# A change to a kernel

A Trainium2 kernel in raw Bass. Each change is traced through the code before it is run; then its result is given, and at the end why.

## The inputs

From the reference program:

~~~python
kernel_name = 'mk_vit_tower_d1_tok_img512_r4_b00faf'
~~~

The reference program's inputs, by name, type and shape:

~~~text
x: float32 [128, 2, 104, 104]
L0_tok_gamma: float32 [10, 104, 104]
L0_tok_beta: float32 [10, 104, 104]
L0_tok_W: float32 [128, 10, 8, 8]
L0_tok_b: float32 [128]
L0_attn_Wq: float32 [128, 128]
L0_attn_bq: float32 [128]
L0_attn_Wv: float32 [128, 128]
L0_attn_bv: float32 [128]
L0_attn_hyperplanes: float32 [17, 5]
L0_ffn_ln1_g: float32 [128]
L0_ffn_ln1_b: float32 [128]
L0_ffn_Wq: float32 [128, 128]
L0_ffn_bq: float32 [128]
L0_ffn_Wk: float32 [128, 128]
L0_ffn_bk: float32 [128]
L0_ffn_Wv: float32 [128, 128]
L0_ffn_bv: float32 [128]
L0_ffn_Wo: float32 [128, 128]
L0_ffn_bo: float32 [128]
L0_ffn_gate_W: float32 [128, 8]
L0_ffn_gate_b: float32 [8]
L0_ffn_W1: float32 [8, 128, 512]
L0_ffn_b1: float32 [8, 512]
L0_ffn_W2: float32 [8, 512, 128]
L0_ffn_b2: float32 [8, 128]
~~~

## The kernel

This version passes the check below. Parts that the changes do not touch are left out, as marked.

~~~python
from contextlib import ExitStack
import concourse.bass as bass
import numpy as np
from concourse import mybir
F32 = mybir.dt.float32
BF16 = mybir.dt.bfloat16
I32 = mybir.dt.int32
U32 = mybir.dt.uint32
ALU = mybir.AluOpType
ACT = mybir.ActivationFunctionType
AX = mybir.AxisListType
IMG, CH, SIDE, HP, PATCH = 128, 2, 104, 4, 8
GRID = SIDE // PATCH
T = GRID * GRID
NBLK = GRID + 1
E = 128
H, D = 8, 16
SRC = 5
PAIRS = IMG // 2
N2 = 2 * T
TP = 192
REM = T - 128
NT = IMG * T
TILES = NT // 128
NE, FF = 8, 512
# ... lines 26 to 34 left out
def after(eng, sem, value):
    if isinstance(value, int) and value <= 0:
        return
    eng.wait_ge(sem, value)
# ... lines 39 to 41 left out
def rsqrt(nc, eng, sem, before, v, y, t, bits):
    ops = nc.vector
    done = 0
    def link(ins):
# ... lines 46 to 48 left out
        eng.wait_ge(sem, before + done)
# ... lines 50 to 56 left out
def hold(pool, passed):
    pool.sem_inc(passed, 1)
class Names:
    def __init__(self, nc, ctx, stage):
        self.nc, self.ctx, self.stage, self.sems = nc, ctx, stage, {}
    def sem(self, name):
        if name not in self.sems:
            self.sems[name] = self.ctx.enter_context(self.nc.semaphore(f"{self.stage}_{name}"))
        return self.sems[name]
    def clear(self):
        with self.nc.Block() as block:
            @block.gpsimd
            def _(pool):
                for s in self.sems.values():
                    pool.sem_clear(s)
    def sb(self, name, shape, dt=F32):
        return self.ctx.enter_context(self.nc.sbuf_tensor(f"{self.stage}_{name}", shape, dt))
    def ps(self, name, shape, dt=F32):
        return self.ctx.enter_context(self.nc.psum_tensor(f"{self.stage}_{name}", shape, dt))
def patch_tokens(nc, hT, ident, ximg, xblk, xpatch, gam, bet, wtok, btok):
# ... lines 77 to 82 left out
    NQ = len(STARTS)
    NG = GRID * NQ
    NX, NB, NR, NBL, NPT = 3, 6, 2, 4, 3
    EARLY = 2 * NQ
    EV = 3
    AD = 5
    with ExitStack() as ctx:
        n = Names(nc, ctx, "tok")
        sem = n.sem
        gam_sb = n.sb("gam", [128, SRC, T])
        bet_sb = n.sb("bet", [128, SRC, T])
        w_sb = n.sb("w", [128, SRC, E])
# ... lines 95 to 100 left out
        bits = n.sb("bits", [128, 1], I32)
# ... lines 102 to 104 left out
        blk = [n.sb(f"blk{r}", [128, NBLK, IMG]) for r in range(NBL)]
        pat = [n.sb(f"pat{r}", [128, GRID, IMG]) for r in range(NPT)]
        xg = [n.sb(f"xg{r}", [128, SRC, 4 * IMG]) for r in range(NX)]
        cor = [n.sb(f"cor{r}", [128, 4, IMG]) for r in range(NR)]
        psg = n.ps("psg", [128, 512])
        psm = n.ps("psm", [128, 512])
        pst = [n.ps(f"pst{k}", [128, 512]) for k in range(NB)]
        xi = hT[:, :].rearrange("p (c k) -> p c k", c=NCH)
        hv = hT[:, :].rearrange("p (b t) -> p b t", t=T)
# ... lines 114 to 127 stand in the diff
            else:
# ... lines 129 to 137 stand in the diff
        with nc.Block() as block:
            @block.sync
            def _(sp):
                def load(i):
                    last = (i - 2) * NQ
# ... lines 143 to 148 stand in the diff
                sp.dma_start(blk[0][:], xblk[:, 0]).then_inc(sem("blk_first"), 16)
                load(0)
                sp.dma_start(w_sb[:], wtok).then_inc(sem("w"), 16)
# ... lines 152 to 154 left out
                for i in range(2, GRID):
                    load(i)
            @block.tensor
            def _(pe):
# ... lines 159 to 168 stand in the diff
                pe.wait_ge(sem("gam"), 16)
                pe.wait_ge(sem("w"), 16)
                for g in range(NB):
                    group(g)
                pe.wait_ge(sem("bet"), 32)
                for k, x in enumerate((gam_sb, bet_sb)):
                    for s in range(SRC):
                        last = nc.tensor.matmul(psg[:, k * T:(k + 1) * T], w_sb[:, s, :], x[:, s, :], start=s == 0,
                                                stop=s == SRC - 1)
                last.then_inc(sem("gb"), 1)
                pe.wait_ge(sem("wide"), 2)
                for k in range(2):
                    last = nc.tensor.matmul(psm[:, k * 128:(k + 1) * 128], wide[:, k, :], ident[:], start=True, stop=True)
                last.then_inc(sem("turned"), 1)
                for g in range(NB, NG):
                    group(g)
            @block.scalar
            def _(act):
                for c in range(NCH):
                    act.dma_start(xi[:, c, :], ximg[:, c, :]).then_inc(sem(f"x{c}"), 16)
                act.wait_ge(sem("pilot"), 1)
                for c in range(NCH):
                    act.wait_ge(sem(f"x{c}"), 16)
# ... lines 192 to 198 stand in the diff
                        t = i * GRID + j0 + j
                        last = nc.scalar.activation(cor[g % NR][:, j, :], mrb[:], ACT.Identity, bias=bT[:, t:t + 1],
                                                    scale=ngT[:, t:t + 1])
                    last.then_inc(sem("cor"), 1)
            @block.gpsimd
            def _(pool):
                def add(g):
                    i, j0, m = where(g)
# ... lines 207 to 210 left out
                                            ALU.add).then_inc(sem("add"), 1)
                pool.wait_ge(sem("gam"), 16)
                for k in range(NG + AD):
                    if k < NG and on_pool(k):
                        scale(pool, nc.gpsimd, k, "by_pool")
# ... lines 216 to 218 left out
            def _(dve):
# ... lines 220 to 262 left out
                rsqrt(nc, dve, sem("rsqrt"), 0, st[:, 8:9], st[:, 9:10], st[:, 11:12], bits[:])
# ... lines 264 to 273 left out
                def evac(g):
                    i, j0, m = where(g)
# ... lines 276 to 287 left out
    def __init__(self, i, number, it=None):
        self.i, self.number, self.it = i, number, it
    def mod(self, d, r):
        return (self.number + d) % r
# ... lines 292 to 297 left out
    def has(self, d):
        return self.it is not None or 0 <= self.number + d < PAIRS
# ... lines 300 to 310 left out
def until(eng, sem, value, total):
    if isinstance(value, int):
        value = min(value, total)
    after(eng, sem, value)
def lsh_attention(nc, hT, ident, a, drams):
    scale = 1.0 / float(np.sqrt(E))
    den_dram, rec_dram, max_dram, std_dram = drams
    VC = 13
    with ExitStack() as ctx:
        n = Names(nc, ctx, "lsh")
        sem = n.sem
        wq, sel = n.sb("wq", [128, 2, 128]), n.sb("sel", [128, 2, E])
        wv, hyp = n.sb("wv", [128, E]), n.sb("hyp", [128, 128])
        col = n.sb("col", [128, 8])
        mean_w = n.sb("mean_w", [128, 128])
        rest_one = n.sb("rest_one", [128, 2, 4])
        below = n.sb("below", [128, 1])
        cent = [n.sb(f"cent{p}", [128, N2]) for p in range(2)]
        sqr = n.sb("sqr", [128, N2])
        vrow = n.sb("vrow", [1, N2])
        vc, var, vneg, rstd, nwt, half3 = (n.sb(x, [N2 // VC, VC]) for x in ("vc", "var", "vneg", "rstd", "nwt", "half3"))
        nbits = n.sb("nbits", [N2 // VC, VC], I32)
        rsb = [n.sb(f"rsb{p}", [128, N2]) for p in range(2)]
# ... lines 334 to 340 stand in the diff
        nmb = [n.sb(f"nmb{im}", [128, 3, 4, T]) for im in range(2)]
        vm = [n.sb(f"vm{p}", [128, 2, H, 32]) for p in range(2)]
        vr = [n.sb(f"vr{p}", [128, 2, 2, 4, 32]) for p in range(2)]
        osb = [n.sb(f"osb{p}", [128, 2, N2]) for p in range(2)]
# ... lines 345 to 353 stand in the diff
            return ap.rearrange("p (i t) -> p i t", t=T)
        def h_of(p):
            return hT[:, bass.ds(p * N2, N2)]
        with nc.Block() as block:
            @block.sync
            def _(sp):
                loads = ((wq, a["lsh_wq"]), (sel, a["lsh_sel"]), (wv, a["lsh_wv"]), (hyp, a["lsh_hyp"]),
                         (col, a["lsh_cols"]), (mean_w, a["mean_w"]), (rest_one, a["rest_one"]))
# ... lines 362 to 365 left out
            def _(dve):
                cleared = (*xh, *qp, *bits, *vm, *vr, *nm, *nmb)
# ... lines 368 to 372 left out
                nc.vector.tensor_scalar(below[:], col[:, 2:3], -1.0, None, ALU.mult)
                for b in vm:
                    nc.vector.memset(b[:, :, :, D:D + 1], 1.0)
# ... lines 376 to 378 left out
        with nc.Block() as block:
            @block.sync
            def _(sp):
                def keys_max(s, d, im):
                    p = s.i + d
                    after(sp, sem("sub"), 8 * p + (4 * im - 4))
                    hold(sp, sem("pass"))
# ... lines 386 to 395 left out
                def store_max(s, im):
                    p = s.i + 1
                    sp.wait_ge(sem("nmT"), 2 * p + (im + 1))
                    hold(sp, sem("pass"))
                    after(sp, sem(f"nmb{im}"), 48 * p)
                    sp.dma_start(max_dram[im].rearrange("g j t -> (g j) t"), nmT[im][:]).then_inc(sem("m_st"), 16)
                def step(s):
                    i = s.i
                    if s.has(3):
                        p = s.mod(3, 2)
                        sp.wait_ge(sem("rs"), (i + 4) * NEWTON_OPS)
                        hold(sp, sem("pass"))
                        after(sp, sem(f"rsb{p}"), 16 * s.half(3))
                        sp.dma_start(std_dram[p, 0:N2].rearrange("(r c) -> r c", c=VC), rstd[:]).then_inc(sem("std_st"), 16)
                    if s.has(-2):
                        p = s.mod(-2, 2)
                        sp.wait_ge(sem("rec_st"), 16 * (i - 1))
                        hold(sp, sem("pass"))
                        after(sp, sem("att"), i - 3)
                        for g in range(2):
                            sp.dma_start(rbc[p][64 * g:64 * g + 64, :], rec_dram[p].rearrange(
                                "(j g o t) -> g j o t", j=4, g=2, o=1)[g].broadcast_to([4, D, N2])).then_inc(
# ... lines 418 to 420 left out
                    if s.has(3):
                        p = s.mod(3, 2)
                        sp.wait_ge(sem("std_st"), 16 * (i + 4))
                        hold(sp, sem("pass"))
                        after(sp, sem("xh"), i + 2)
                        sp.dma_start(rsb[p][:], std_dram[p, 0:N2].rearrange("(o c) -> o c", o=1).broadcast_to(
                            [128, N2])).then_inc(sem(f"rsb{p}"), 16)
                    if s.has(-1):
                        p = s.mod(-1, 2)
                        sp.wait_ge(sem("osb"), 2 * i)
                        hold(sp, sem("pass"))
                        after(sp, sem("den"), 16 * (i - 2))
                        sp.dma_start(den_dram[p].rearrange("(j c) -> j c", j=4),
                                     osb[p][D:128:32].rearrange("j g t -> j (g t)")).then_inc(sem("den_st"), 16)
                    if s.has(1):
                        store_max(s, 0)
                    if s.has(-1):
                        p = s.mod(-1, 2)
                        sp.wait_ge(sem("den_st"), 16 * i)
                        hold(sp, sem("pass"))
                        after(sp, sem("rec"), i - 1)
                        sp.dma_start(den[:], den_dram[p].rearrange("(r c) -> r c", c=26)).then_inc(sem("den"), 16)
                    if s.has(4):
                        sp.wait_ge(sem("vrow"), i + 5)
                        hold(sp, sem("pass"))
                        after(sp, sem("vread"), i + 4)
                        sp.dma_start(vc[:], vrow[:]).then_inc(sem("vc"), 16)
                    if s.has(1):
                        keys_max(s, 1, 0)
                    if s.has(-1):
                        p = s.mod(-1, 2)
                        sp.wait_ge(sem("rec"), i)
                        hold(sp, sem("pass"))
                        after(sp, sem("att"), i - 2)
                        sp.dma_start(rec_dram[p].rearrange("(r c) -> r c", c=26), rec[:]).then_inc(sem("rec_st"), 16)
                    if s.has(1):
                        store_max(s, 1)
                steps(sp, LEAD, LAG, LOOP0, step)
# ... lines 459 to 495 stand in the diff
                            mm(ps_o[32 * j:32 * j + 32, g * T:(g + 1) * T], vm[par][:, im, 4 * g + j, :],
                               p[:, j, g * T:(g + 1) * T], start=True, stop=False)
                        for j in range(4):
                            last = mm(ps_o[32 * j:32 * j + 32, g * T:(g + 1) * T], vr[par][:, im, g, j, :],
# ... lines 500 to 602 stand in the diff
            @block.scalar
            def _(act):
                fn = nc.scalar.activation
                def exponentials(s, d, im, x):
                    i, p = s.i + d, scr[s.mod(d, 2)][im]
                    act.wait_ge(sem("sub"), 8 * i + (4 * im + 2 * x + 2))
                    fn(p[:, 2 * x:2 * x + 2, :], p[:, 2 * x:2 * x + 2, :], ACT.Exp,
                       scale=scale).then_inc(sem("exp"), 1)
                def with_bias(s):
                    p, q = s.i + 2, qp[s.mod(2, 3)]
# ... lines 613 to 625 stand in the diff
                    fn(sqr[:], cent[s.mod(4, 2)][:], ACT.Square).then_inc(sem("sq"), 1)
# ... lines 627 to 633 stand in the diff
                    if im == 0:
                        after(act, sem("num"), c - 1)
                        after(act, sem("den_st"), 16 * (c - 1))
                    fn(o[:, :, im * T:(im + 1) * T], two(ps_o[:, 0:N2]), ACT.Copy).then_inc(sem("osb"), 1)
                def v_copy(s):
# ... lines 639 to 695 stand in the diff
                    after(dve, sem("mT"), 2 * p + (im - 1))
                    nc.vector.tensor_reduce(
                        nm[im][:, :, 0:4].rearrange("p x j -> p j x"),
                        scr[s.mod(1, 2)][im][:, :, :].rearrange("p j (x t) -> p j x t", t=T), AX.X, ALU.max,
                        negate=True).then_inc(sem("max"), 1)
                def max_rows(s, im):
# ... lines 702 to 717 stand in the diff
                                                ALU.is_ge, ALU.subtract).then_inc(sem("bits"), 1)
                def normal(s):
                    p = s.mod(3, 2)
                    dve.wait_ge(sem(f"rsb{p}"), 16 * (s.half(3) + 1))
                    dve.wait_ge(sem("cent"), s.i + 4)
                    after(dve, sem("v"), s.i + 1)
                    nc.vector.tensor_tensor(xh[s.mod(3, 3)][:, :, 0:T], two(cent[p][:]), two(rsb[p][:]),
                                            ALU.mult).then_inc(sem("xh"), 1)
                def guess(s):
# ... lines 727 to 730 left out
                    nc.vector.tensor_scalar(var[:], vc[:], EPS_LN, None, ALU.add).then_inc(sem("vread"), 1)
                    dve.wait_ge(sem("vread"), nth + 1)
                    nc.vector.tensor_scalar(nbits[:], var[:].bitcast(I32), 1, None,
                                            ALU.arith_shift_right).then_inc(sem("seed"), 1)
                    dve.wait_ge(sem("seed"), 3 * nth + 1)
                    nc.vector.tensor_scalar(vneg[:], var[:], -0.5, None, ALU.mult).then_inc(sem("seed"), 1)
                    nc.vector.tensor_scalar(rstd[:].bitcast(I32), nbits[:], -1.0, RSQRT_MAGIC, ALU.mult,
                                            ALU.add).then_inc(sem("seed"), 1)
                def divide(s):
# ... lines 740 to 743 left out
                    nc.vector.tensor_tensor(att[p][:], rbc[p][:], g1[:, 0:N2], ALU.mult).then_inc(sem("att"), 1)
                def reciprocals(s):
                    dve.wait_ge(sem("den"), 16 * s.i)
# ... lines 747 to 767 stand in the diff
                        reciprocals(s)
                    if s.has(-2):
                        divide(s)
# ... lines 771 to 774 left out
            def _(pool):
                def less_max(s, im, x):
                    i, p = s.i, scr[s.mod(0, 2)][im]
# ... lines 778 to 791 left out
                def residual(s):
                    c, p = s.i - 3, s.mod(-3, 2)
                    pool.wait_ge(sem("att"), c + 1)
                    nc.gpsimd.tensor_tensor(h_of(c), h_of(c), att[p][:], ALU.add).then_inc(sem("hnew"), 1)
# ... lines 796 to 808 left out
def ffn_attention(nc, hT, ident, a, drams, sorted_dram, run, weights):
    scale = 0.25
    den_dram, rec_dram, std_dram = drams
    VC = 13
    RV = N2 // VC
    NV = VC + 3
    BATCHES = PAIRS + 7
    WQ = 32 * 4
    EX = E + NE
# ... lines 818 to 821 left out
    with ExitStack() as ctx:
        n = Names(nc, ctx, "att")
        sem = n.sem
        wq, wk, woT = (n.sb(x, [128, 2, WQ]) for x in ("wq", "wk", "woT"))
        wv, wo = n.sb("wv", [128, E]), n.sb("wo", [128, E])
        col = n.sb("col", [128, 8])
        mean_w, center_x = n.sb("mean_w", [128, 128]), n.sb("center_x", [128, EX])
# ... lines 829 to 832 left out
        cent = [n.sb(f"cent{p}", [128, N2]) for p in range(3)]
        sqr = n.sb("sqr", [128, N2])
        vrow = n.sb("vrow", [1, N2])
        vc, var, vneg, rstd, nwt, half3 = (n.sb(x, [128, NV]) for x in ("vc", "var", "vneg", "rstd", "nwt", "half3"))
        nbits = n.sb("nbits", [128, NV], I32)
        rsb = [n.sb(f"rsb{p}", [128, N2]) for p in range(2)]
        xh = [n.sb(f"xh{p}", [128, 2, TP]) for p in range(6)]
        qp = [n.sb(f"qp{p}", [128, 2, 2, TP]) for p in range(3)]
        kp = [n.sb(f"kp{p}", [128, 2, 2, TP]) for p in range(3)]
        vm = [n.sb(f"vm{p}", [128, 2, H, 32]) for p in range(2)]
        vr = [n.sb(f"vr{p}", [128, 2, 4, 32]) for p in range(2)]
        nmx = [n.sb(f"nmx{p}", [128, 3, 128]) for p in range(2)]
        prob = [n.sb(f"prob{im}", [128, 4, 3 * T]) for im in range(2)]
        osb = [n.sb(f"osb{p}", [128, 2, N2]) for p in range(2)]
# ... lines 847 to 857 left out
        g0, g1 = n.ps("g0", [128, 512]), n.ps("g1", [128, 512])
        ps_s = n.ps("s", [128, 4, 512])
        ps_o = n.ps("o", [128, 2, 512])
# ... lines 861 to 863 left out
        def two(ap):
            return ap.rearrange("p (i t) -> p i t", t=T)
        def h_of(p):
            return hT[:, bass.ds(p * N2, N2)]
        def groups(r):
            return ((0, 1), (2, 3)) if r % 2 == 0 else ((2, 3), (0, 1))
        with nc.Block() as block:
# ... lines 871 to 882 left out
            def _(pe):
                pe.wait_ge(sem("loaded"), 1)
                nc.tensor.matmul(g1[:, 0:1], wo[:], col[:, 4:5], start=True, stop=True).then_inc(sem("wb"), 1)
                pe.wait_ge(sem("gain"), 2)
                nc.tensor.matmul(g0[:, 0:NE], center_x[:, 0:E], ident_x[:, E:EX], start=True, stop=True)
                nc.tensor.matmul(g0[:, NE:2 * NE], bwide[:], gw[:], start=True, stop=True).then_inc(sem("cg"), 1)
# ... lines 889 to 893 left out
            def _(dve):
                dve.wait_ge(sem("loaded"), 1)
                nc.vector.tensor_copy(upper[:], bwide[:]).then_inc(sem("upper"), 1)
                nc.vector.tensor_scalar(ident_x[:, E:EX], gw[:], col[:, 6:7], None, ALU.mult).then_inc(sem("gain"), 1)
# ... lines 898 to 907 left out
                nc.vector.tensor_scalar(bwide[:], bwide[:], col[:, 7:8], None, ALU.mult).then_inc(sem("gain"), 1)
                dve.wait_ge(sem("wb"), 1)
                nc.vector.tensor_tensor(woT[:, 0, D:D + 1], g1[:, 0:1], col[:, 5:6], ALU.add).then_inc(sem("folds"), 1)
                dve.wait_ge(sem("cg"), 1)
                nc.vector.tensor_copy(center_x[:, E:EX], g0[:, 0:NE]).then_inc(sem("folds"), 1)
# ... lines 913 to 920 left out
        with nc.Block() as block:
            @block.sync
            def _(sp):
                def step(s):
# ... lines 925 to 929 left out
                    if s.has(-1):
                        p = s.mod(-1, 2)
                        sp.wait_ge(sem("osb"), i)
# ... lines 933 to 941 left out
                        sp.wait_ge(sem("vrow"), i + 5)
                        hold(sp, sem("pass"))
# ... lines 944 to 948 left out
                        hold(sp, sem("pass"))
# ... lines 950 to 954 left out
                        hold(sp, sem("pass"))
# ... lines 956 to 959 left out
                        hold(sp, sem("pass"))
                        until(sp, sem("xh"), i + 2, PAIRS)
# ... lines 962 to 974 left out
            def _(pe):
                mm = nc.tensor.matmul
                def scores(s, r):
# ... lines 978 to 982 left out
                            pe.wait_ge(sem("qe"), 2 * i + 4)
# ... lines 984 to 999 left out
                    for g in range(2):
                        for j, (w, x, rows, _) in sorted(by_group.items()):
                            at = slice(32 * j, 32 * j + rows)
                            mm(ps_s[:, j, g * T:(g + 1) * T], w[at, g, im, 0:128], x[at, g, im, 0:T],
                               start=True, stop=True)
                    for g in range(2):
                        for j, (w, x, rows, made) in sorted(by_group.items()):
                            at = slice(32 * j, 32 * j + rows)
# ... lines 1008 to 1011 left out
                def weighted(s, d, im):
                    c, par = s.i + d, s.mod(d, 2)
                    pe.wait_ge(sem("exp"), 4 * c + (2 * im + 2))
                    if im == 0:
                        pe.wait_ge(sem("ve"), c + 1)
                        after(pe, sem("osb"), c)
# ... lines 1018 to 1021 left out
                    for j in range(4):
                        for g in range(2):
                            at = slice(64 * g, 64 * g + REM)
# ... lines 1025 to 1033 left out
                        until(pe, sem("qe"), 2 * p + 4, 2 * PAIRS)
                        if s.it is None:
                            until(pe, sem("ve"), p + 1, PAIRS)
# ... lines 1037 to 1042 left out
                def mean(s):
                    until(pe, sem("ke"), 2 * s.i + 4, 2 * PAIRS)
                    if s.it is None:
                        until(pe, sem("cent"), s.i + 4, PAIRS)
                    mm(g1[:, 0:N2], mean_w[:], h_of(s.i + 4), start=True, stop=True).then_inc(sem("mean"), 1)
                def variance(s):
                    until(pe, sem("qm"), 2 * s.i + 2, 2 * PAIRS)
                    if s.it is None:
                        until(pe, sem("vrow"), s.i + 4, PAIRS)
                        until(pe, sem("ke"), 2 * s.i + 4, 2 * PAIRS)
                    pe.wait_ge(sem("sq"), s.i + 5)
                    mm(g0[:, 0:N2], mean_w[:], sqr[:], start=True, stop=True).then_inc(sem("var"), 1)
                def values(s):
                    until(pe, sem("cent"), s.i + 5, PAIRS)
                    pe.wait_ge(sem("xh"), s.i + 2)
                    x = xh[s.mod(1, 6)]
                    for im in range(2):
                        mm(g1[:, im * E:(im + 1) * E], x[:, im, 0:128], wv[:], start=True, stop=True)
                    for im in range(2):
                        for g in range(2):
                            last = mm(g1[64 * g:64 * g + 64, 2 * E + 64 * im:2 * E + 64 * im + 64], x[:, im, 128:TP],
                                      wv[:, 64 * g:64 * g + 64], start=True, stop=True)
                    last.then_inc(sem("v"), 1)
# ... lines 1066 to 1068 left out
                        pe.wait_ge(sem("xh"), s.i + 3)
                        until(pe, sem("vrow"), s.i + 5, PAIRS)
# ... lines 1071 to 1073 left out
                        until(pe, sem("ve"), s.i + 2, PAIRS)
                        if s.it is None:
                            until(pe, sem("cent"), s.i + 5, PAIRS)
                    mm((g0, g1)[g][:, 0:N2], wq[:, g, :], x, start=True, stop=True).then_inc(sem("q"), 1)
                def output(s):
                    until(pe, sem("qe"), 2 * s.i + 5, 2 * PAIRS)
# ... lines 1080 to 1117 left out
                        until(pe, sem("qe"), 2 * s.i + 6, 2 * PAIRS)
# ... lines 1119 to 1154 left out
                def exponentials(s, r):
                    i, im = s.i, r // 2
                    if r % 2 == 0:
                        after(act, sem("pv"), 2 * i + (im - 1))
                    j = groups(r)[1][0]
                    act.wait_ge(sem("b"), 4 * i + (r + 1))
                    fn(prob[im][:, j:j + 2, :], ps_s[:, j:j + 2, 0:3 * T], ACT.Exp,
                       scale=scale).then_inc(sem("exp"), 1)
                def outputs(s):
                    i, p = s.i, s.mod(-1, 2)
                    act.wait_ge(sem("pv"), 2 * i)
                    after(act, sem("oh"), i - 2)
                    after(act, sem("den_st"), 16 * (i - 2))
                    fn(osb[p][:], ps_o[:, :, 0:N2], ACT.Copy).then_inc(sem("osb"), 1)
                def square(s):
                    act.wait_ge(sem("cent"), s.i + 5)
                    after(act, sem("var"), s.i + 4)
                    fn(sqr[:], cent[s.mod(4, 3)][:], ACT.Square).then_inc(sem("sq"), 1)
                def v_row(s):
                    act.wait_ge(sem("var"), s.i + 5)
                    after(act, sem("vc"), 16 * (s.i + 4))
                    fn(vrow[:], g0[0:1, 0:N2], ACT.Copy).then_inc(sem("vrow"), 1)
                def v_copy(s):
                    i, par = s.i, s.mod(1, 2)
                    act.wait_ge(sem("v"), i + 2)
                    after(act, sem("pv"), 2 * i)
                    fn(vm[par][:, :, :, 0:D], g1[:, 0:2 * E].rearrange("p (i h d) -> p i h d", i=2, d=D), ACT.Copy)
                    fn(vr[par][:, :, :, 0:D], g1[:, 2 * E:3 * E].rearrange("p (i h d) -> p i h d", i=2, d=D),
                       ACT.Copy).then_inc(sem("ve"), 1)
# ... lines 1184 to 1235 left out
                def row_max(s, r):
                    i, im = s.i, r // 2
                    if r % 2 == 0:
                        after(dve, sem("m"), 2 * i + (im + 1))
                    j = groups(r)[0][0]
                    dve.wait_ge(sem("a"), 4 * i + (4 + r + 1))
                    nc.vector.tensor_reduce(
                        nmx[im][:, :, 32 * j + D:32 * j + D + 33:32].rearrange("p x j -> p j x"),
                        ps_s[:, j:j + 2, 0:3 * T].rearrange("p j (x t) -> p j x t", t=T),
                        AX.X, ALU.max, negate=True).then_inc(sem("max"), 1)
# ... lines 1246 to 1251 left out
                    dve.wait_ge(sem("mean"), s.i + 5)
                    after(dve, sem("sq"), s.i + 2)
                    after(dve, sem("xh"), s.i + 2)
                    nc.vector.tensor_tensor(cent[s.mod(4, 3)][:], h_of(s.i + 4), g1[:, 0:N2],
                                            ALU.subtract).then_inc(sem("cent"), 1)
# ... lines 1257 to 1275 left out
                                            ALU.mult).then_inc(sem("xh"), 1)
# ... lines 1277 to 1375 left out
                def scaled(s):
                    i, p = s.i, s.mod(-5, 3)
                    pool.wait_ge(sem("rs"), (i + 3) * NEWTON_OPS)
                    after(pool, sem(f"sent{p}"), 48 * s.third(-5))
                    nc.gpsimd.tensor_tensor(rows[p][:, :, 0:E],
                                            yl[s.mod(-5, 3)][:, 0:YW].rearrange("p (c e) -> p c e", c=3)[:, :, 0:E],
                                            rstd[:, VC:NV].rearrange("p (c o) -> p c o", o=1).broadcast_to([128, 3, E]),
                                            ALU.mult).then_inc(sem("u"), 1)
                    nc.gpsimd.tensor_copy(rows[p][:, :, 2 * E], token_no[:, bass.ds(i - 5, 1), :].rearrange(
                        "p o c -> p (o c)")).then_inc(sem("no"), 1)
# ... lines 1386 to 1391 left out
                    hold(pool, sem("pass"))
# ... lines 1393 to 1430 left out
        sem = n.sem
        lanes, col = n.sb("lanes", [128, 10, NE]), n.sb("col", [128, 8])
# ... lines 1433 to 1468 left out
                hold(pool, sem("pass"))
# ... lines 1470 to 1505 left out
        def has(s):
            return not isinstance(s, int) or 0 <= s < SLOTS
# ... lines 1508 to 1515 left out
                    hold(sp, sem("pass"))
# ... lines 1517 to 1528 left out
                    hold(pool, sem("pass"))
# ... lines 1530 to 1634 left out
        ident = ctx.enter_context(nc.sbuf_tensor("ident", [128, 128], F32))
# ... lines 1636 to 1727 left out
~~~

## The check

Each version is built for the chip and then run in the instruction-level simulator with its race detector on. The run must end, and the outputs must be finite and agree with the reference within bounds. A version can fail by a data race, a semaphore race, a deadlock, NaN or inf, wrong values, a read of memory that it has not written, or a refusal by the build. The simulator fills memory that was never written with NaN and refuses most reads of bytes that still belong to an earlier tile.

## Change 1, to the kernel above

~~~diff
--- before.py
+++ after.py
@@ -114,14 +114,14 @@
         def on_pool(g):
             return g < EARLY or g % NQ == NQ - 1
         def scaled(g, pool):
-            return sum(SRC for k in range(g) if on_pool(k) == pool)
+            return sum(SRC if pool else SRC - 1 for k in range(g) if on_pool(k) == pool)
         def where(g):
             i, q = divmod(g, NQ)
             return i, STARTS[q], WIDTHS[q]
         def tokens(g, ap):
             i, j0, m = where(g)
             return ap[:, :, i * GRID + j0:i * GRID + j0 + m]
-        def scale(eng, ops, g, made):
+        def inputs(eng, g):
             i, j0, m = where(g)
             if i == 0:
                 eng.wait_ge(sem("blk_first"), 16)
@@ -129,9 +129,14 @@
                 eng.wait_ge(sem(f"row{(i - 1) % NPT}"), 32 * ((i - 1) // NPT + 1))
             eng.wait_ge(sem(f"row{i % NPT}"), 32 * (i // NPT + 1))
             after(eng, sem("done"), g - NX + 1)
+        def scale(eng, ops, g, made):
+            inputs(eng, g)
+            i, j0, m = where(g)
             top, low = blk[i % NBL], blk[(i + 1) % NBL]
             t0 = i * GRID + j0
             for s, (x, j) in enumerate(((pat[i % NPT], j0), (low, j0), (low, j0 + 1), (top, j0), (top, j0 + 1))):
+                if s == 0 and not on_pool(g):
+                    continue
                 out = xg[g % NX][:, s, 0:m * IMG].rearrange("p (j b) -> p j b", b=IMG)
                 by = gam_sb[:, s, t0:t0 + m].rearrange("p (j o) -> p j o", o=1).broadcast_to([128, m, IMG])
                 ops.tensor_tensor(out, x[:, j:j + m, :], by, ALU.mult).then_inc(sem(made), 1)
@@ -143,6 +148,8 @@
                     after(sp, sem("by_pool"), scaled(last, True))
                     hold(sp, sem("pass"))
                     after(sp, sem("by_dve"), scaled(last, False))
+                    hold(sp, sem("pass"))
+                    after(sp, sem("by_act"), scaled(last, False) // (SRC - 1))
                     sp.dma_start(blk[(i + 1) % NBL][:], xblk[:, i + 1]).then_inc(sem(f"row{i % NPT}"), 16)
                     sp.dma_start(pat[i % NPT][:], xpatch[:, i]).then_inc(sem(f"row{i % NPT}"), 16)
                 sp.dma_start(gam_sb[:], gam).then_inc(sem("gam"), 16)
@@ -159,10 +166,13 @@
                 def group(g):
                     i, j0, m = where(g)
                     after(pe, sem("evac"), g - NB + 1)
-                    before = scaled(g, on_pool(g))
+                    before = scaled(g, on_pool(g)) - (0 if on_pool(g) else 1)
                     acc = pst[g % NB][:, 0:m * IMG]
                     for s in range(SRC):
-                        pe.wait_ge(sem("by_pool" if on_pool(g) else "by_dve"), before + s + 1)
+                        if s == 0 and not on_pool(g):
+                            pe.wait_ge(sem("by_act"), scaled(g, False) // (SRC - 1) + 1)
+                        else:
+                            pe.wait_ge(sem("by_pool" if on_pool(g) else "by_dve"), before + s + 1)
                         last = nc.tensor.matmul(acc, w_sb[:, s, :], xg[g % NX][:, s, 0:m * IMG], start=s == 0,
                                                 stop=s == SRC - 1)
                     last.then_inc(sem("done"), 1)
@@ -192,7 +202,19 @@
                     act.wait_ge(sem("rows"), max(2, 4 * c))
                     nc.scalar.activation(xi[:, c, :], xi[:, c, :], ACT.Square, bias=st[:, 4:5]).then_inc(sem("sq"), 1)
                 act.wait_ge(sem("ready"), 4)
-                for g in range(NG):
+                act.wait_ge(sem("gam"), 16)
+                for k in range(NG + EV):
+                    if k < NG and not on_pool(k):
+                        inputs(act, k)
+                        i, j0, m = where(k)
+                        for j in range(j0, j0 + m):
+                            t = i * GRID + j
+                            last = nc.scalar.activation(xg[k % NX][:, 0, (j - j0) * IMG:(j - j0 + 1) * IMG],
+                                                        pat[i % NPT][:, j, :], ACT.Copy, scale=gam_sb[:, 0, t:t + 1])
+                        last.then_inc(sem("by_act"), 1)
+                    if k < EV:
+                        continue
+                    g = k - EV
                     i, j0, m = where(g)
                     after(act, sem("add"), g - NR + 1)
                     for j in range(m):
@@ -334,7 +356,7 @@
         xh = [n.sb(f"xh{p}", [128, 2, TP]) for p in range(3)]
         qp = [n.sb(f"qp{p}", [128, 2, 2, TP]) for p in range(3)]
         bits = [n.sb(f"bits{p}", [128, 2, 2, TP], BF16) for p in range(2)]
-        fac = [n.sb(f"fac{im}", [128, 4, 3 * T], BF16) for im in range(2)]
+        fac = n.sb("fac", [128, 4, 3 * T], BF16)
         scr = [[n.sb(f"scr{p}{im}", [128, 4, 3 * T]) for im in range(2)] for p in range(2)]
         nm = [n.sb(f"nm{im}", [128, 3, 32]) for im in range(2)]
         nmT = [n.sb(f"nmT{im}", [64, T]) for im in range(2)]
@@ -345,9 +367,8 @@
         den, rec = n.sb("den", [104, 26]), n.sb("rec", [104, 26])
         rbc = [n.sb(f"rbc{p}", [128, N2]) for p in range(2)]
         att = [n.sb(f"att{p}", [128, N2]) for p in range(2)]
-        g0, g1 = n.ps("g0", [128, 512]), n.ps("g1", [128, 512])
+        g0, g1, g2 = (n.ps(x, [128, 512]) for x in ("g0", "g1", "g2"))
         ps_s = n.ps("s", [128, 4, 512])
-        ps_f = n.ps("f", [128, 512])
         ps_o = n.ps("o", [128, 512])
         LEAD, LAG, LOOP0 = 4, 3, 6
         def two(ap):
@@ -459,37 +480,31 @@
             @block.tensor
             def _(pe):
                 mm = nc.tensor.matmul
-                def scores(s, im):
-                    p, q = s.i + 1, qp[s.mod(1, 3)]
-                    pe.wait_ge(sem("qe"), 2 * p + 2)
-                    after(pe, sem("stt"), 2 * p + im)
+                def strips(x, w, sem_name):
                     for g in range(2):
                         for j in range(4):
                             at = slice(32 * j, 32 * j + 32)
-                            mm(ps_s[:, j, g * T:(g + 1) * T], q[at, g, im, 0:128], q[at, g, im, 0:T],
-                               start=True, stop=True)
+                            mm(ps_s[:, j, g * T:(g + 1) * T], x[at, g, w, 0:128], x[at, g, w, 0:T], start=True, stop=True)
                     for g in range(2):
                         for j in range(4):
                             at = slice(32 * j, 32 * j + 32)
-                            last = mm(ps_s[64 * g:64 * g + 64, j, 2 * T:3 * T], q[at, g, im, 128:TP], q[at, g, im, 0:T],
+                            last = mm(ps_s[64 * g:64 * g + 64, j, 2 * T:3 * T], x[at, g, w, 128:TP], x[at, g, w, 0:T],
                                       start=True, stop=True)
-                    last.then_inc(sem("s"), 1)
-                def buckets(s, d, im, j):
-                    p, b = s.i + d, bits[s.mod(d, 2)]
-                    at = slice(32 * j, 32 * j + 32)
+                    last.then_inc(sem(sem_name), 1)
+                def scores(s, im):
+                    pe.wait_ge(sem("fe"), 2 * s.i + (3 + im))
+                    strips(qp[s.mod(1, 3)], im, "s")
+                def buckets(s, d, im):
+                    p = s.i + d
                     pe.wait_ge(sem("bits"), 2 * p + 2)
-                    after(pe, sem("fe"), 8 * p + (4 * im + j))
-                    for g in range(2):
-                        mm(ps_f[:, g * T:(g + 1) * T], b[at, g, im, 0:128], b[at, g, im, 0:T], start=True, stop=True)
-                    for g in range(2):
-                        last = mm(ps_f[64 * g:64 * g + 64, 2 * T:3 * T], b[at, g, im, 128:TP], b[at, g, im, 0:T],
-                                  start=True, stop=True)
-                    last.then_inc(sem("f"), 1)
+                    after(pe, sem("stt"), 2 * p + im)
+                    strips(bits[s.mod(d, 2)], im, "f")
                 def weighted(s, d, im):
                     c, par = s.i + d, s.mod(d, 2)
                     pe.wait_ge(sem("exp"), 4 * c + (2 * im + 2))
                     pe.wait_ge(sem("ve"), c + 1)
                     after(pe, sem("osb"), 2 * c + im)
+                    until(pe, sem("nmT"), 2 * s.i + (2 if im else 3), 2 * PAIRS)
                     p = scr[par][im]
                     for g in range(2):
                         for j in range(4):
@@ -500,103 +515,83 @@
                                       p[:, j, 2 * T:3 * T], start=False, stop=True)
                     last.then_inc(sem("pv"), 1)
                 def maxima(s, im):
-                    p, g = s.i + 1, g0
+                    p = s.i + 1
                     pe.wait_ge(sem("max"), 2 * p + (im + 1))
-                    if im:
-                        pe.wait_ge(sem("ve"), p + 1)
-                    else:
-                        until(pe, sem("bits"), 2 * p + 3, 2 * PAIRS)
-                        if s.it is None:
-                            until(pe, sem("nmT"), 2 * s.i + 2, 2 * PAIRS)
+                    after(pe, sem("nmT"), 2 * p + im)
+                    after(pe, sem("osb"), 2 * s.i + im)
                     for x in range(2):
-                        mm(g[32 * x:32 * x + 32, 0:128], nm[im][:, x, :], ident[:], start=True, stop=True)
+                        mm(ps_o[32 * x:32 * x + 32, N2:N2 + 128], nm[im][:, x, :], ident[:], start=True, stop=True)
                     for x in range(2):
-                        last = mm(g[32 * x:32 * x + 32, 128:T], nm[im][:, 2, :], ident[:, 64 * x:64 * x + REM],
-                                  start=True, stop=True)
+                        last = mm(ps_o[32 * x:32 * x + 32, N2 + 128:N2 + T], nm[im][:, 2, :],
+                                  ident[:, 64 * x:64 * x + REM], start=True, stop=True)
                     last.then_inc(sem("mT"), 1)
-                def mean(s):
-                    until(pe, sem("qe"), 2 * s.i + 5, 2 * PAIRS)
-                    if s.it is None:
-                        until(pe, sem("vrow"), s.i + 4, PAIRS)
-                        until(pe, sem("att"), s.i - 2, PAIRS)
-                    mm(g1[:, 0:N2], mean_w[:], h_of(s.i + 4), start=True, stop=True).then_inc(sem("mean"), 1)
                 def project(s):
                     p, x = s.i + 2, xh[s.mod(2, 3)][:, :, 0:T]
                     pe.wait_ge(sem("xh"), p + 1)
+                    until(pe, sem("bits"), 2 * p - 1, 2 * PAIRS)
+                    mm(g0[:, 0:N2], wq[:, 0, :], x, start=True, stop=True).then_inc(sem("q"), 1)
+                    until(pe, sem("bits"), 2 * p, 2 * PAIRS)
                     until(pe, sem("att"), s.i - 2, PAIRS)
-                    if s.it is None:
-                        until(pe, sem("vrow"), s.i + 4, PAIRS)
-                        until(pe, sem("bits"), 2 * s.i + 4, 2 * PAIRS)
-                    mm(g1[:, 0:N2], wq[:, 0, :], x, start=True, stop=True).then_inc(sem("q"), 1)
-                    until(pe, sem("nmT"), 2 * s.i + 2, 2 * PAIRS)
-                    mm(g0[:, 0:N2], wq[:, 1, :], x, start=True, stop=True).then_inc(sem("q"), 1)
+                    mm(g1[:, 0:N2], wq[:, 1, :], x, start=True, stop=True).then_inc(sem("q"), 1)
+                def mean(s):
+                    after(pe, sem("vrow"), s.i + 4)
+                    until(pe, sem("ve"), s.i + 1, PAIRS)
+                    mm(g2[:, 0:N2], mean_w[:], h_of(s.i + 4), start=True, stop=True).then_inc(sem("mean"), 1)
+                def values(s):
+                    until(pe, sem("cent"), s.i + 5, PAIRS)
+                    until(pe, sem("vrow"), s.i + 4, PAIRS)
+                    pe.wait_ge(sem("xh"), s.i + 2)
+                    x = xh[s.mod(1, 3)]
+                    for im in range(2):
+                        mm(g2[:, im * E:(im + 1) * E], x[:, im, 0:128], wv[:], start=True, stop=True)
+                    for im in range(2):
+                        for g in range(2):
+                            last = mm(g2[64 * g:64 * g + 64, 2 * E + 64 * im:2 * E + 64 * im + 64], x[:, im, 128:TP],
+                                      wv[:, 64 * g:64 * g + 64], start=True, stop=True)
+                    last.then_inc(sem("v"), 1)
                 def planes(s):
                     p, q = s.i + 2, qp[s.mod(2, 3)]
                     pe.wait_ge(sem("qe"), 2 * p + 2)
                     mm(g0[:, 0:N2], hyp[:], q[:, 0, :, 0:T], start=True, stop=True).then_inc(sem("hyp"), 1)
-                    until(pe, sem("cent"), s.i + 5, PAIRS)
                     mm(g1[:, 0:N2], hyp[:], q[:, 1, :, 0:T], start=True, stop=True).then_inc(sem("hyp"), 1)
                 def variance(s):
                     pe.wait_ge(sem("sq"), s.i + 5)
-                    until(pe, sem("bits"), 2 * s.i + 6, 2 * PAIRS)
-                    mm(g1[:, 0:N2], mean_w[:], sqr[:], start=True, stop=True).then_inc(sem("var"), 1)
-                def values(s):
-                    pe.wait_ge(sem("nmT"), 2 * s.i + 3)
-                    pe.wait_ge(sem("xh"), s.i + 2)
-                    x = xh[s.mod(1, 3)]
-                    for im in range(2):
-                        mm(g0[:, im * E:(im + 1) * E], x[:, im, 0:128], wv[:], start=True, stop=True)
-                    for im in range(2):
-                        for g in range(2):
-                            last = mm(g0[64 * g:64 * g + 64, 2 * E + 64 * im:2 * E + 64 * im + 64], x[:, im, 128:TP],
-                                      wv[:, 64 * g:64 * g + 64], start=True, stop=True)
-                    last.then_inc(sem("v"), 1)
+                    pe.wait_ge(sem("cent"), s.i + 5)
+                    until(pe, sem("ve"), s.i + 2, PAIRS)
+                    mm(g2[:, 0:N2], mean_w[:], sqr[:], start=True, stop=True).then_inc(sem("var"), 1)
                 def numerators(s):
                     p, o = s.i - 2, osb[s.mod(-2, 2)]
-                    until(pe, sem("vrow"), s.i + 5, PAIRS)
                     pe.wait_ge(sem("osb"), 2 * p + 2)
-                    if s.it is None:
-                        until(pe, sem("bits"), 2 * s.i + 6, 2 * PAIRS)
-                        until(pe, sem("att"), p, PAIRS)
+                    until(pe, sem("bits"), 2 * s.i + 6, 2 * PAIRS)
+                    until(pe, sem("att"), p, PAIRS)
                     for g in range(2):
                         last = mm(g1[:, 0:N2], sel[:, g, :], o[:, g, :], start=g == 0, stop=g == 1)
                     last.then_inc(sem("num"), 1)
                 def step(s):
-                    if s.has(1):
-                        scores(s, 0)
-                        buckets(s, 1, 1, 0)
                     if s.has(2):
                         project(s)
-                    if s.has(1):
-                        buckets(s, 1, 1, 1)
                     if s.has(4):
                         mean(s)
+                    if s.has(1):
+                        scores(s, 0)
                     if s.has(-1):
                         weighted(s, -1, 1)
-                    if s.has(1):
-                        buckets(s, 1, 1, 2)
                     if s.has(2):
                         planes(s)
                     if s.has(1):
-                        buckets(s, 1, 1, 3)
+                        values(s)
+                        buckets(s, 1, 1)
+                    if s.has(4):
+                        variance(s)
+                    if s.has(1):
                         maxima(s, 0)
                         scores(s, 1)
-                    if s.has(4):
-                        variance(s)
-                    if s.has(2):
-                        buckets(s, 2, 0, 0)
-                    if s.has(1):
-                        values(s)
-                    if s.has(2):
-                        buckets(s, 2, 0, 1)
                     if s.has(0):
                         weighted(s, 0, 0)
-                    if s.has(2):
-                        buckets(s, 2, 0, 2)
                     if s.has(-2):
                         numerators(s)
                     if s.has(2):
-                        buckets(s, 2, 0, 3)
+                        buckets(s, 2, 0)
                     if s.has(1):
                         maxima(s, 1)
                 steps(pe, LEAD, LAG, LOOP0, step)
@@ -613,13 +608,13 @@
                     after(act, sem("s"), 2 * s.i)
                     for g in range(2):
                         act.wait_ge(sem("q"), 2 * p + (g + 1))
-                        fn(q[:, g, :, 0:T], two((g1, g0)[g][:, 0:N2]), ACT.Identity,
+                        fn(q[:, g, :, 0:T], two((g0, g1)[g][:, 0:N2]), ACT.Identity,
                            bias=col[:, g:g + 1]).then_inc(sem("qe"), 1)
-                def same(s, d, im, j):
+                def same(s, d, im):
                     p = s.i + d
-                    act.wait_ge(sem("f"), 8 * p + (4 * im + j + 1))
-                    after(act, sem("stt"), 2 * p + (im - 1))
-                    fn(fac[im][:, j, :], ps_f[:, 0:3 * T], ACT.Relu, bias=col[:, 3:4], scale=2.0).then_inc(sem("fe"), 1)
+                    act.wait_ge(sem("f"), 2 * p + (im + 1))
+                    after(act, sem("stt"), 2 * p + im)
+                    fn(fac[:], ps_s[:, :, 0:3 * T], ACT.Relu, bias=col[:, 3:4], scale=2.0).then_inc(sem("fe"), 1)
                 def square(s):
                     act.wait_ge(sem("cent"), s.i + 5)
                     after(act, sem("var"), s.i + 4)
@@ -627,7 +622,7 @@
                 def v_row(s):
                     act.wait_ge(sem("var"), s.i + 5)
                     after(act, sem("vc"), 16 * (s.i + 4))
-                    fn(vrow[:], g1[0:1, 0:N2], ACT.Copy).then_inc(sem("vrow"), 1)
+                    fn(vrow[:], g2[0:1, 0:N2], ACT.Copy).then_inc(sem("vrow"), 1)
                 def outputs(s, d, im):
                     c, o = s.i + d, osb[s.mod(d, 2)]
                     act.wait_ge(sem("pv"), 2 * c + (im + 1))
@@ -639,57 +634,45 @@
                     p, par = s.i + 1, s.mod(1, 2)
                     act.wait_ge(sem("v"), p + 1)
                     after(act, sem("pv"), 2 * p - 2)
-                    fn(vm[par][:, :, :, 0:D], g0[:, 0:2 * E].rearrange("p (i h d) -> p i h d", i=2, d=D), ACT.Copy)
+                    fn(vm[par][:, :, :, 0:D], g2[:, 0:2 * E].rearrange("p (i h d) -> p i h d", i=2, d=D), ACT.Copy)
                     for g in range(2):
                         at = slice(64 * g, 64 * g + 64)
-                        last = fn(vr[par][at, :, g, :, 0:D], g0[at, 2 * E:3 * E].rearrange(
+                        last = fn(vr[par][at, :, g, :, 0:D], g2[at, 2 * E:3 * E].rearrange(
                             "p (i h d) -> p i h d", i=2, d=D), ACT.Copy)
                     last.then_inc(sem("ve"), 1)
                 def step(s):
                     if s.has(-1):
                         exponentials(s, -1, 1, 1)
-                    if s.has(1):
-                        same(s, 1, 1, 0)
                     if s.has(2):
                         with_bias(s)
-                    if s.has(1):
-                        same(s, 1, 1, 1)
+                    if s.has(4):
+                        square(s)
                     if s.has(0):
                         exponentials(s, 0, 0, 0)
                     if s.has(-1):
                         outputs(s, -1, 1)
                     if s.has(1):
-                        same(s, 1, 1, 2)
-                    if s.has(4):
-                        square(s)
-                    if s.has(1):
-                        same(s, 1, 1, 3)
+                        v_copy(s)
+                        same(s, 1, 1)
                     if s.has(0):
                         exponentials(s, 0, 0, 1)
                     if s.has(4):
                         v_row(s)
+                    if s.has(0):
+                        outputs(s, 0, 0)
+                        exponentials(s, 0, 1, 0)
                     if s.has(2):
-                        same(s, 2, 0, 0)
-                    if s.has(1):
-                        v_copy(s)
-                    if s.has(2):
-                        same(s, 2, 0, 1)
-                    if s.has(0):
-                        exponentials(s, 0, 1, 0)
-                        outputs(s, 0, 0)
-                    if s.has(2):
-                        same(s, 2, 0, 2)
-                        same(s, 2, 0, 3)
+                        same(s, 2, 0)
                 steps(act, LEAD, LAG, LOOP0, step)
             @block.vector
             def _(dve):
                 def products(s, im):
                     p = s.i + 1
                     dve.wait_ge(sem("s"), 2 * p + (im + 1))
-                    dve.wait_ge(sem("fe"), 8 * p + (4 * im + 4))
+                    dve.wait_ge(sem("fe"), 2 * p + (im + 1))
                     after(dve, sem("pv"), 2 * p + (im - 3))
                     nc.vector.scalar_tensor_tensor(
-                        scr[s.mod(1, 2)][im][:], fac[im][:], 30.0, ps_s[:, :, 0:3 * T], ALU.add, ALU.mult).then_inc(sem("stt"), 1)
+                        scr[s.mod(1, 2)][im][:], fac[:], 30.0, ps_s[:, :, 0:3 * T], ALU.add, ALU.mult).then_inc(sem("stt"), 1)
                 def row_max(s, im):
                     p = s.i + 1
                     dve.wait_ge(sem("stt"), 2 * p + (im + 1))
@@ -702,16 +685,16 @@
                     p = s.i + 1
                     dve.wait_ge(sem("mT"), 2 * p + (im + 1))
                     after(dve, sem("m_st"), 16 * (2 * p + (im - 1)))
-                    nc.vector.tensor_copy(nmT[im][:], g0[0:64, 0:T]).then_inc(sem("nmT"), 1)
+                    nc.vector.tensor_copy(nmT[im][:], ps_o[0:64, N2:N2 + T]).then_inc(sem("nmT"), 1)
                 def center(s):
                     dve.wait_ge(sem("mean"), s.i + 5)
                     after(dve, sem("sq"), s.i + 3)
                     after(dve, sem("xh"), s.i + 3)
-                    nc.vector.tensor_tensor(cent[s.mod(4, 2)][:], h_of(s.i + 4), g1[:, 0:N2],
+                    nc.vector.tensor_tensor(cent[s.mod(4, 2)][:], h_of(s.i + 4), g2[:, 0:N2],
                                             ALU.subtract).then_inc(sem("cent"), 1)
                 def signs(s):
                     p, b = s.i + 2, bits[s.mod(2, 2)]
-                    after(dve, sem("f"), 8 * s.i + 8)
+                    after(dve, sem("f"), 2 * s.i + 2)
                     for g in range(2):
                         dve.wait_ge(sem("hyp"), 2 * p + (g + 1))
                         nc.vector.tensor_scalar(b[:, g, :, 0:T], two((g0, g1)[g][:, 0:N2]), below[:], 0.5,
@@ -747,21 +730,19 @@
                     after(dve, sem("rec_st"), 16 * (s.i - 1))
                     nc.vector.reciprocal(rec[:], den[:]).then_inc(sem("rec"), 1)
                 def step(s):
-                    if s.has(1):
-                        products(s, 0)
                     if s.has(4):
                         center(s)
                     if s.has(1):
+                        products(s, 0)
                         row_max(s, 0)
                     if s.has(2):
                         signs(s)
                     if s.has(1):
                         max_rows(s, 0)
                         products(s, 1)
+                        row_max(s, 1)
                     if s.has(3):
                         normal(s)
-                    if s.has(1):
-                        row_max(s, 1)
                     if s.has(4):
                         guess(s)
                     if s.has(-1):
~~~

### Trace

**Step 1. Hunks in order.**
- `scaled` counts 5 per pool group and 4 per DVE group. `scale` is split into `inputs` plus a loop that skips s=0 off the pool.
- SP `load` gains a wait on the new semaphore `by_act`.
- PE `group` takes s=0 of a DVE group from `by_act`.
- ACT writes `xg[k % NX][:, 0]`, with `cor` delayed by EV=3.
- lsh: `fac` becomes one tile. PSUM `ps_f` goes and `g2` comes.
- PE: `strips` writes scores and buckets into `ps_s`. `maxima` moves to `ps_o` columns N2 onward. mean, values and variance move to `g2`; project and planes use g0/g1.
- ACT: `same` is done once per image. DVE `products`, `max_rows`, `center` and `signs` follow. Step orders change on three engines.

**Step 2. Token counts.** Does PE wait for the right products? With c earlier DVE groups, `before = 4c - 1`, so s=1 waits 4c+1 and s=4 waits 4c+4, matching four increments per group. s=0 waits `by_act` c+1, and ACT's last of m activations increments once. ACT is strict FIFO in the Trainium skill's PSUM page. Pool groups keep 5c+s+1.

**Step 3. Bytes of the new ACT product.** It reads `pat[i % NPT][:, j, :]` and `gam_sb[:, 0, t:t+1]`, the same operands as the removed s=0 product, and writes columns `(j - j0) * IMG` onward. `act.wait_ge(sem("gam"), 16)` and `inputs(act, k)` cover the sources. Slot reuse: `done >= k-2` means group k-3 has been read. A `[P,1]` scale on an ACTIVATE is allowed by the ScalarE page; the bias stays immediate. The Trainium skill names no bar on Copy with such a scale.

**Step 4. Can SP overwrite `pat` while ACT reads?** `load(i)` replaces row i-3's `pat`. It waits for all groups below (i-2)*NQ on `by_pool`, `by_dve` and `scaled(last, False) // (SRC - 1)` on `by_act`, the exact ACT count. For small `last` the value is 0 and `after` skips it; no ACT group exists there, since g < EARLY is on the pool. A later load of the same `row` semaphore starts only after those counts, so no ACT wait is met by a wrong increment.

**Step 5. Token deadlock?** ACT trip k waits `done >= k-2`, then issues cor(k-3), which waits add(k-5). Pool issues add(k-5) at its trip k, after a scale that needs only `done >= k-2`. PE group k-3 needs `by_act` from an earlier ACT trip and evac(k-9), which is older. Each edge points backward. The middle of the DVE loop is left out, so its exact order is unseen.

**Step 6. PSUM space and columns.** Banks: g0, g1, g2, four of s, one of o: eight. In `ps_o`, N2+T = 338+169 = 507, within 512. In `strips`, 3T = 507. Row tile 32j writes only bank j of `ps_s`, so no two row tiles share a bank.

**Step 7. `has_written` in `ps_o`.** `maxima` uses start=True, which clears whole-bank bits in quadrants 0 and 1. Could it fall between the two halves of a weighted sum? `weighted` issues its start and stop matmuls contiguously, and PE matmuls stay in program order. Within a quadrant, g=0 finishes before g=1 starts. No open group is cleared.

**Step 8. `ps_o` between engines.** PE order in step i: weighted(i-1,1), maxima(i+1,0), weighted(i,0), maxima(i+1,1).
- maxima 0 waits osb 2i, the count after outputs(i-1,1). maxima 1 waits 2i+1, after outputs(i,0).
- weighted(-1,1) waits nmT 2i+2, i.e. max_rows 1 of the prior step, pair i. weighted(0,0) waits 2i+3, i.e. max_rows 0 of pair i+1.

At i=-1 the osb values are -2 and -1 and are skipped, with no earlier weighted. At i=PAIRS-1 the value 2i+3 is clipped to 2*PAIRS. Thus ACT and DVE reads of the bank are also kept apart through PE.

**Step 9. `ps_s` and `fac`.** The sequence is bucket(p,0), score(p,0), bucket(p,1), score(p,1).
- Bucket waits stt 2p+im, the preceding product. `same` waits f 2p+im+1 and stt 2p+im.
- `scores` waits fe 2i+3+im = 2p+1+im. `products` waits s and fe 2p+im+1.

At i=-1: fe 1 comes from bucket(2,0) at i=-2, and fe 2 from `same(s, 1, 1)` in the step. One `fac` is enough under these waits.

**Step 10. Removed `qe` wait.** Does `scores` read finished `qp`? Pair i+1 was projected in step i-1, where `planes` waited qe 2(i+1)+2 on PE. Reuse by ACT waits s 2i, past scores(i-1,1). `signs` overwrites bits of pair i after f 2i+2, past bucket(i,1).

**Step 11. `g2`.** Order is mean, values, variance.
- mean waits vrow i+4 and ve i+1, the previous step's readers.
- values waits cent i+5, so `center` has read the mean.
- variance waits ve i+2, so v_copy has read the values; v_row then follows var.

At i=-4 the mean waits are 0 and -3 and are skipped; variance's ve is skipped until i=-1, where it is 1. In the tail cent and vrow clip to PAIRS.

**Step 12. g0/g1.** project g0 waits bits 2i+3 (signs of the prior pair, half 0). g1 waits bits 2i+4 and att i-2, the divide after the last numerators. planes waits qe 2p+2. numerators waits bits 2i+6 and att i-2. `with_bias` uses `(g0, g1)[g]`, agreeing with project.

**Step 13. Cycle in the new step order?** mean → center → square; center → values → v_copy → variance; bucket(1,1) → same(1,1); products 0 → row_max 0 → maxima 0 → max_rows 0; scores 1 → products 1 → row_max 1; weighted(0,0) after exp 4i+2, then outputs(0,0). outputs(0,0) also needs num i-1 from numerators of the same step. Those wait osb 2i-2, bits 2i+6 and att i-2, none behind that output. bucket(2,0) needs products 1. maxima 1 needs outputs(0,0). v_row precedes outputs, so SP's vrow wait and DVE's guess can proceed. The place of max_rows 1 in DVE's step and Pool's loop are left out. SP's printed waits fit a max_rows 1 at the step's end.

**Step 14. Buffers with changed users.** `scr` reuse waits pv 2p+im-3, which is weighted(p-2,im). `vm` waits pv 2p-2, weighted(p-2,1). `xh` reuse waits v i+1, values of pair i in step i-1. `nm` waits mT 2p+im-1. Each count still names the last reader under the new order.

**Step 15. Weighing.** No printed line yields a fault. The riskiest access is `maxima` sharing the `ps_o` bank with open outputs, closed by its osb wait and by weighted's `until(pe, sem("nmT"), 2 * s.i + (2 if im else 3), 2 * PAIRS)`. The residual risk lies in unseen Pool and DVE order, which could only give a deadlock. The forecast is a pass.

Verdict before the run: it passes the check (chance of passing: 87 in 100).

### Result

The version passed the check.

## Why change 1 passed

A near version failed with a data race:

~~~text
PsumBankConflict: PSUM bank conflict (core 0): PE WRITE(lsh_o) and the earlier DVE READ(lsh_o) both use PSUM bank 7, partitions 0-31, and nothing orders them: the earlier instruction is DVE instruction #316 and engine PE is only synchronized with DVE instructions through #313.
Prior Instruction I-6484 : DVE TensorCopy wait:S[lsh_m_st]>=16 out=[dt.float32@lsh_nmT0_set:[[169, 64], [1, 169]]] in=[dt.float32@lsh_o_set+338:[[512, 64], [1, 169]]]  update:S[lsh_nmT]++1
[cut]
~~~

From that version to this one:

~~~diff
--- before.py
+++ after.py
@@ -505,4 +505,5 @@
                     pe.wait_ge(sem("ve"), c + 1)
                     after(pe, sem("osb"), 2 * c + im)
+                    until(pe, sem("nmT"), 2 * s.i + (2 if im else 3), 2 * PAIRS)
                     p = scr[par][im]
                     for g in range(2):
@@ -518,4 +519,5 @@
                     pe.wait_ge(sem("max"), 2 * p + (im + 1))
                     after(pe, sem("nmT"), 2 * p + im)
+                    after(pe, sem("osb"), 2 * s.i + im)
                     for x in range(2):
                         mm(ps_o[32 * x:32 * x + 32, N2:N2 + 128], nm[im][:, x, :], ident[:], start=True, stop=True)
~~~

`maxima` now writes `ps_o` at columns 338 to 506, in the bank where `weighted` writes columns 0 to 337. Disjoint columns give no protection. The PSUM page's rule is that two engines must not access one bank × quadrant at once. Before the change the transposed maxima went to `g0`.

The near version lacks both added waits. In its message, DVE #316 is `max_rows` reading `lsh_o` at offset 338 into `lsh_nmT0`. Its `lsh_m_st` wait of 16 equals `16 * (2 * p + (im - 1))`, so im = 0 and p = 1: step 0. The printed part of the message does not name the PE instruction. It is likely the first matmul of `weighted(s, 0, 0)` in that step, since PE follows DVE only through #313.

The added line is `until(pe, sem("nmT"), 2 * s.i + (2 if im else 3), 2 * PAIRS)`. At step 0 with im = 0 it waits for 3, which is the count that this very copy produces.

The other addition, `after(pe, sem("osb"), 2 * s.i + im)`, keeps `maxima` behind ACT's copy of the same bank. No printed run isolates its removal (not run).

On a chip. No chip run of this version is shown, and a pass in the simulator leaves that open.

The trace in hindsight. The forecast was right. Step 8 decided it: counts 2i+2 and 2i+3 for `weighted`, 2i and 2i+1 for `maxima`, all confirmed by recount.

Step 5 is false in "needs only `done >= k-2`": `inputs` also waits on `blk_first` in row 0 and on `row` semaphores in every row. Step 4's backward counts for the loads still close that cycle.

Step 15's "could only give a deadlock" is unproven: the order of `max_rows` also decides which copy meets an `nmT` count. Steps 5, 13 and 15 rest partly on left-out Pool and DVE lines. The pass settles their open doubt about deadlock in the simulator.

To carry over. When a result moves into spare columns of a PSUM bank that another accumulation uses, check that each matmul writer waits for every other engine's last read of that bank in the quadrants it writes, in both directions, however disjoint the columns.
